# A change to a kernel

A Trainium2 kernel in raw Bass. Each change is traced through the code before it is run; then its result is given, and at the end why.

## The inputs

From the reference program:

~~~python
kernel_name = 'mk_metaformer_d1_conv_nchw96_r4_876c02'
~~~

The reference program's inputs, by name, type and shape:

~~~text
x: float32 [8, 24, 64, 64]
L0_ffn_W1: float32 [96, 24]
L0_ffn_b1: float32 [96]
L0_ffn_W2: float32 [24, 96]
L0_ffn_b2: float32 [24]
~~~

## The kernel

This version passes the check below.

~~~python
import math
from contextlib import ExitStack
from types import SimpleNamespace
import concourse.bass as bass
from concourse import mybir
ALU = mybir.AluOpType
AX_X = mybir.AxisListType.X
AX_XY = mybir.AxisListType.XY
I32 = mybir.dt.int32
ACT = mybir.ActivationFunctionType
F32 = mybir.dt.float32
F16 = mybir.dt.float16
E5M2 = mybir.dt.float8e5
U16 = mybir.dt.uint16
BF16 = mybir.dt.bfloat16
P = 128
B, C, H, W = 8, 24, 64, 64
HIDDEN = 4 * C
HALVES = 2
PIX = B * H * W // P // HALVES
GROUPS = 4
GPIX = PIX // GROUPS
Q = 4
J = GPIX // Q
JP = J // 2
CQ = C * Q
TILES = Q * HIDDEN // P
NG = HALVES * GROUPS
UNITS = 4
UG = NG // UNITS
UPIX = PIX * HALVES // UNITS
SLABS = 2
CB = 2
CS = C // SLABS
QUAD = 32
QUADS = P // QUAD
S_MIN, S_MAX, ALPHA = 1, 5, 5.0
BASE_CUT = [0.5 + math.log(k / (8 - k)) / ALPHA for k in (1, 3, 5, 7)]
ADJ_CUT = [0.5 - math.log(3) / ALPHA, 0.5 + math.log(3) / ALPHA]
NEWTON = 4
EPS_MAG = 1e-6
EPS_V = 1e-6
FLAT = 8e-7
EPS_LN_C = 1e-6
EPS_LN_T = 1e-5
NY = 3
NH = 2
NZ = 2
WARM = 10
ADD_ON_VECTOR = [6, 7]
ADD_ON_POOL = [n for n in range(NG) if n not in ADD_ON_VECTOR]
def metaformer_block(nc, x, consts, w1, b1, w2, b2, out):
    with ExitStack() as ctx:
        def sb(name, shape, dt):
            return ctx.enter_context(nc.sbuf_tensor(name, shape, dt))
        def pb(name, shape, dt):
            return ctx.enter_context(nc.psum_tensor(name, shape, dt))
        def sem(name):
            return ctx.enter_context(nc.semaphore(name))
        X = sb("X", [P, NG, C, GPIX], F32)
        D = sb("D", [P, NG, C, GPIX], F32)
        F = sb("F", [P, NG, C, GPIX], F32)
        SQ = sb("SQ", [P, SLABS, UG, CS * GPIX], F32)
        CST = sb("CST", [P, consts.shape[1]], F32)
        ident = CST[:, 0:P]
        v_flat = CST[:, P:P + PIX]
        mask1 = CST[0:CQ, P + PIX:P + PIX + Q]
        mask2 = CST[:, P + PIX + Q:P + PIX + Q + TILES * Q]
        w1f = sb("w1f", [CQ, HIDDEN], F32)
        w2f = sb("w2f", [P, TILES, C], F32)
        b1f = sb("b1f", [P, TILES], F32)
        b2f = sb("b2f", [P, CQ], F32)
        w1q = sb("w1q", [CQ, Q, HIDDEN], E5M2)
        w2q = sb("w2q", [P, TILES, C, Q], E5M2)
        b1e = sb("b1e", [P, TILES], E5M2)
        b2e = sb("b2e", [P, CQ], E5M2)
        b1q = sb("b1q", [P, TILES], F32)
        b2q = sb("b2q", [P, CQ], F16)
        identq = sb("identq", [P, P], BF16)
        warm = sb("warm", [P, 512], BF16)
        eps0 = sb("eps0", [P, 1], F32)
        epsc = sb("epsc", [P, 1], F32)
        epst = sb("epst", [P, 1], F32)
        fac = sb("fac", [P, HALVES, PIX], F32)
        vinv = sb("vinv", [P, PIX], F32)
        xg = sb("xg", [P, HALVES, PIX], F32)
        quad = sb("quad", [P, QUAD], F32)
        peak = sb("peak", [QUAD, P], F32)
        peak1 = sb("peak1", [QUAD, 1], F32)
        uneven = sb("uneven", [QUAD, 1], I32)
        quad_t = sb("quad_t", [P, QUAD], F32)
        quad_r = sb("quad_r", [P, 1], F32)
        spread = sb("spread", [P, QUAD], F32)
        turned = sb("turned", [P, PIX], F32)
        pad_a = sb("pad_a", [P, 2, W + 2], F32)
        pad_b = sb("pad_b", [P, 2, W + 2], F32)
        flat_a = sb("flat_a", [P, 2, W], F32)
        flat_b = sb("flat_b", [P, 2, W], F32)
        root = sb("root", [P, 2, W], F32)
        rng = sb("rng", [P, 1], F32)
        rinv = sb("rinv", [P, 1], F32)
        quarter = sb("quarter", [P, 4], F32)
        base = sb("base", [P, 4], F32)
        stride = sb("stride", [P, W, 8], F32)
        hit = sb("hit", [P, W, 8], F32)
        left = sb("left", [P, 1, 8], F32)
        m = sb("m", [P, UNITS, UPIX], F32)
        xsum = sb("xsum", [P, UNITS, UPIX], F32)
        res = sb("res", [P, UNITS, UPIX], F32)
        var = sb("var", [P, UNITS, UPIX], F32)
        std = sb("std", [P, UNITS, UPIX], F32)
        r = sb("r", [P, UNITS, UPIX], F32)
        a = sb("a", [P, UNITS, UPIX], F32)
        k = sb("k", [P, UNITS, UPIX], F32)
        k2 = sb("k2", [P, UNITS, UPIX], F32)
        std2 = sb("std2", [P, UNITS, UPIX], F32)
        g = sb("g", [P, UNITS, UPIX], F32)
        XQ = sb("XQ", [P, 2, JP, CQ, 2], E5M2)
        XT = sb("XT", [CQ, 2, JP * P], BF16)
        Y16 = sb("Y16", [P, NY, J * P], F16)
        H16 = sb("H16", [P, NH, J * P], F16)
        HQ = sb("HQ", [P, 2, TILES, J * P], U16)
        Z1 = sb("Z1", [P, 2, J, CQ], F16)
        Z2 = sb("Z2", [P, NZ, J, CQ], F16)
        pH = pb("pH", [P, 2, J * P], F32)
        pT = pb("pT", [P, JP * P], BF16)
        pY = pb("pY", [P, 2, 512], F32)
        pS = pb("pS", [P, 2, UG, CB, GPIX], F32)
        s_x = [[sem(f"s_x{u}{i}") for i in range(SLABS)] for u in range(UNITS)]
        s_cst = sem("s_cst")
        s_w = sem("s_w")
        s_idq = sem("s_idq")
        s_wq = sem("s_wq")
        s_warm = sem("s_warm")
        s_eps = sem("s_eps")
        s_sum = sem("s_sum")
        s_mean = sem("s_mean")
        s_d = sem("s_d")
        s_sq = sem("s_sq")
        s_ssq = sem("s_ssq")
        s_var = sem("s_var")
        s_std = sem("s_std")
        s_flag = sem("s_flag")
        s_link = sem("s_link")
        s_again = sem("s_again")
        s_gen = [sem(f"s_gen{h}") for h in range(HALVES)]
        def pass_semaphores(i):
            return SimpleNamespace(
                a=sem(f"s_a{i}"), v2=sem(f"s_v2{i}"), std2=sem(f"s_std2{i}"), g=sem(f"s_g{i}"),
                ad=sem(f"s_ad{i}"), xad=[sem(f"s_xad{i}{n}") for n in range(NG)],
                xq=sem(f"s_xq{i}"), t=sem(f"s_t{i}"), xt=sem(f"s_xt{i}"), h=sem(f"s_h{i}"),
                y16=sem(f"s_y16{i}"), h16=sem(f"s_h16{i}"), hq=sem(f"s_hq{i}"),
                y=sem(f"s_y{i}"), z1=sem(f"s_z1{i}"), z2=sem(f"s_z2{i}"),
                res=sem(f"s_res{i}"), resv=sem(f"s_resv{i}"), out=sem(f"s_out{i}"))
        flat_pass, uneven_pass = pass_semaphores(0), pass_semaphores(1)
        def is_uneven(eng):
            eng.wait_ge(s_flag, 1)
            return eng.value_load(uneven[0:1, :]) != 0
        def result_ready(eng, s, n):
            if n in ADD_ON_VECTOR:
                eng.wait_ge(s.resv, ADD_ON_VECTOR.index(n) + 1)
            else:
                eng.wait_ge(s.res, ADD_ON_POOL.index(n) + 1)
        block = ctx.enter_context(nc.Block())
        @block.sync
        def _(sp):
            def store(s):
                for n in range(NG):
                    result_ready(sp, s, n)
                    sp.dma_start(out[n], F[:, n]).then_inc(s.out, 16)
            sp.dma_start(CST[:, 0:P], consts[:, 0:P]).then_inc(s_cst, 16)
            for u in range(UNITS):
                for i in range(SLABS):
                    sp.dma_start(X[:, u * UG:(u + 1) * UG, i * CS:(i + 1) * CS, :],
                                 x[u * UG:(u + 1) * UG, :, i * CS:(i + 1) * CS, :].rearrange("n p c s -> p n (c s)")
                                 ).then_inc(s_x[u][i], 16)
            store(flat_pass)
            uneven_map = is_uneven(sp)
            sp.wait_ge(flat_pass.out, 16 * NG)
            with sp.If(uneven_map):
                store(uneven_pass)
                sp.wait_ge(uneven_pass.out, 16 * NG)
        @block.gpsimd
        def _(pool):
            def add_conv(s, n):
                if n % UG == 0:
                    pool.wait_ge(s.a, n // UG + 1)
                pool.wait_ge(s_d, SLABS * (n // UG + 1))
                au = a[:, n // UG].rearrange("p (g s) -> p g s", g=UG)[:, n % UG, None, :].broadcast_to([P, C, GPIX])
                nc.gpsimd.tensor_tensor(F[:, n], D[:, n], au, ALU.mult).then_inc(s.ad, 1)
                pool.wait_ge(s.ad, n + 1)
                pool.dma_start(F[:, n], X[:, n], accum_op=ALU.add).then_inc(s.xad[n], 16)
            def add_ffn(s, n):
                pool.wait_ge(s.xad[n], 16)
                pool.wait_ge(s.z2, n + 1)
                fv = F[:, n].rearrange("p c (q j) -> p (c q) j", j=J)
                nc.gpsimd.tensor_tensor(fv, fv, Z2[:, n % NZ].rearrange("p j k -> p k j"), ALU.add).then_inc(s.res, 1)
            def residual(s):
                for n in range(NG + 1):
                    if n < NG:
                        add_conv(s, n)
                    if n >= 1 and n - 1 in ADD_ON_POOL:
                        add_ffn(s, n - 1)
            nc.gpsimd.memset(eps0[:], 1.0).then_inc(s_eps, 1)
            nc.gpsimd.memset(epsc[:], EPS_LN_C).then_inc(s_eps, 1)
            nc.gpsimd.memset(epst[:], EPS_LN_T).then_inc(s_eps, 1)
            residual(flat_pass)
            uneven_map = is_uneven(pool)
            with pool.If(uneven_map):
                pool.wait_ge(flat_pass.out, 16 * NG)
                residual(uneven_pass)
        @block.scalar
        def _(act):
            def square(u, i):
                act.wait_ge(s_d, u * SLABS + i + 1)
                if u >= 1:
                    act.wait_ge(s_ssq, u)
                nc.scalar.activation(SQ[:, i], D[:, u * UG:(u + 1) * UG, i * CS:(i + 1) * CS, :]
                                     .rearrange("p g c s -> p g (c s)"), ACT.Square).then_inc(s_sq, 1)
            def root(u):
                act.wait_ge(s_var, u + 1)
                nc.scalar.activation(std[:, u], var[:, u], ACT.Sqrt, bias=epsc[:], scale=1.0 / C).then_inc(s_std, 1)
            def root2(s, u):
                act.wait_ge(s.v2, u + 1)
                nc.scalar.activation(std2[:, u], k2[:, u], ACT.Sqrt, bias=epst[:], scale=1.0 / C).then_inc(s.std2, 1)
            def first_layer_out(s, u):
                act.wait_ge(s.h, u + 1)
                if u >= NY:
                    act.wait_ge(s.h16, u - NY + 1)
                nc.scalar.activation(Y16[:, u % NY], pH[:, u % 2], ACT.Copy).then_inc(s.y16, 1)
            def second_layer_out(s, n):
                act.wait_ge(s.y, n + 1)
                if n >= 2:
                    act.wait_ge(s.z2, n - 1)
                nc.scalar.activation(Z1[:, n % 2].rearrange("p (a j) k -> p a (j k)", a=2),
                                     pY[:, :, 0:J // 2 * CQ], ACT.Copy).then_inc(s.z1, 1)
            def groups(s, first):
                if first:
                    for i in range(SLABS):
                        square(0, i)
                    root(0)
                root2(s, 0)
                for n in range(NG):
                    u = n // UG
                    for t in range(TILES):
                        if u + 1 < UNITS and n % UG == 1 and t == 0 and first:
                            root(u + 1)
                        first_layer_out(s, n * TILES + t)
                        if u + 1 < UNITS and n % UG == 1 and t == 0:
                            root2(s, u + 1)
                        if t == 0 and n >= 1:
                            second_layer_out(s, n - 1)
                        if u + 1 < UNITS:
                            if first and n % UG == 0 and t >= 1:
                                square(u + 1, t - 1)
                second_layer_out(s, NG - 1)
            act.dma_start(w1f[:], w1).then_inc(s_w, 16)
            act.dma_start(w2f[:], w2).then_inc(s_w, 16)
            act.dma_start(b1f[:], b1).then_inc(s_w, 16)
            act.dma_start(b2f[:], b2).then_inc(s_w, 16)
            act.dma_start(CST[:, P:], consts[:, P:]).then_inc(s_w, 16)
            act.wait_ge(s_eps, 3)
            nc.scalar.activation(eps0[:], eps0[:], ACT.Sqrt)
            groups(flat_pass, True)
            uneven_map = is_uneven(act)
            with act.If(uneven_map):
                groups(uneven_pass, False)
        @block.tensor
        def _(pe):
            def channel_sum(u, i):
                pe.wait_ge(s_x[u][i], 16)
                if u >= 1:
                    pe.wait_ge(s_var, u)
                for c in range(i * CS, (i + 1) * CS, CB):
                    last = nc.tensor.matmul(pS[:, 0], ident, X[:, u * UG:(u + 1) * UG, c:c + CB, :],
                                            start=(c == 0), stop=(c == C - CB))
                if i == SLABS - 1:
                    last.then_inc(s_sum, 1)
            def square_sum(u, i):
                pe.wait_ge(s_sq, u * SLABS + i + 1)
                if i == 0:
                    pe.wait_ge(s_mean, u + 1)
                for c in range(0, CS, CB):
                    last = nc.tensor.matmul(pS[:, 1], ident, SQ[:, i, :, c * GPIX:(c + CB) * GPIX],
                                            start=(i == 0 and c == 0), stop=(i == SLABS - 1 and c == CS - CB))
                if i == SLABS - 1:
                    last.then_inc(s_ssq, 1)
            def transpose_group(s, n):
                pe.wait_ge(s.xq, n + 1)
                if n >= 1:
                    pe.wait_ge(s.xt, n)
                for j in range(JP):
                    last = nc.tensor.transpose(pT[0:CQ, j * P:(j + 1) * P],
                                               XQ[:, n % 2, j].rearrange("p k b -> p (k b)").bitcast(BF16), identq[:])
                last.then_inc(s.t, 1)
            def first_layer(s, n, t):
                u = n * TILES + t
                if t == 0:
                    pe.wait_ge(s.xt, n + 1)
                if u >= 2:
                    pe.wait_ge(s.y16, u - 1)
                for b in range(2):
                    last = nc.tensor.matmul(pH[:, u % 2, b * 512:(b + 1) * 512],
                                            w1q[:].rearrange("k q n -> k (q n)")[:, t * P:(t + 1) * P],
                                            XT[:, n % 2].bitcast(E5M2)[:, b::2],
                                            start=True, stop=True)
                last.then_inc(s.h, 1)
            def second_layer(s, n):
                pe.wait_ge(s.hq, (n + 1) * TILES)
                if n >= 1:
                    pe.wait_ge(s.z1, n)
                for j in range(J):
                    for t in range(TILES):
                        last = nc.tensor.matmul(pY[:, j // (J // 2), j % (J // 2) * CQ:(j % (J // 2) + 1) * CQ],
                                                HQ[:, n % 2, t, j * P:(j + 1) * P].bitcast(E5M2)[:, 0::2],
                                                w2q[:, t].rearrange("p c q -> p (c q)"),
                                                start=(t == 0), stop=(t == TILES - 1))
                last.then_inc(s.y, 1)
            def groups(s, first):
                if first:
                    for i in range(SLABS):
                        channel_sum(0, i)
                    for i in range(SLABS):
                        square_sum(0, i)
                    pe.wait_ge(s_idq, 1)
                    pe.wait_ge(s_wq, 1)
                    for i in range(SLABS):
                        channel_sum(1, i)
                transpose_group(s, 0)
                for t in range(TILES):
                    first_layer(s, 0, t)
                for n in range(NG):
                    u = n // UG
                    if n + 1 < NG:
                        transpose_group(s, n + 1)
                        first_layer(s, n + 1, 0)
                        first_layer(s, n + 1, 1)
                    second_layer(s, n)
                    if first and n % UG == 0 and u + 1 < UNITS:
                        for i in range(SLABS):
                            square_sum(u + 1, i)
                    if n + 1 < NG:
                        first_layer(s, n + 1, 2)
                    if first and n % UG == 1 and u + 2 < UNITS:
                        for i in range(SLABS):
                            channel_sum(u + 2, i)
            pe.wait_ge(s_warm, 1)
            for i in range(WARM):
                nc.tensor.matmul(pY[:, i % 2], warm[:, 0:P], warm[:], start=True, stop=True)
            pe.wait_ge(s_cst, 16)
            groups(flat_pass, True)
            uneven_map = is_uneven(pe)
            with pe.If(uneven_map):
                groups(uneven_pass, False)
        @block.vector
        def _(dve):
            count = [0]
            def link(ins):
                count[0] += 1
                ins.then_inc(s_link, 1)
                dve.wait_ge(s_link, count[0])
            def mean(u):
                dve.wait_ge(s_sum, u + 1)
                nc.vector.tensor_reduce(xsum[:, u], pS[:, 0].rearrange("p g c s -> p g s c"),
                                        AX_X, ALU.add).then_inc(s_mean, 1)
                dve.wait_ge(s_mean, u + 1)
                link(nc.vector.tensor_scalar(m[:, u], xsum[:, u], 1.0 / C, None, ALU.mult))
            def centre(u, i):
                mb = m[:, u].rearrange("p (g s) -> p g s", g=UG)[:, :, None, :].broadcast_to([P, UG, CS, GPIX])
                nc.vector.tensor_tensor(D[:, u * UG:(u + 1) * UG, i * CS:(i + 1) * CS, :],
                                        X[:, u * UG:(u + 1) * UG, i * CS:(i + 1) * CS, :],
                                        mb, ALU.subtract).then_inc(s_d, 1)
            def unevenness(u):
                xu = xg[:, u // 2, u % 2 * UPIX:(u % 2 + 1) * UPIX]
                link(nc.vector.scalar_tensor_tensor(res[:, u], m[:, u], -float(C), xsum[:, u], ALU.mult, ALU.add))
                link(nc.vector.tensor_tensor(xu, res[:, u], r[:, u], ALU.mult))
                link(nc.vector.tensor_reduce(quad[:, u:u + 1], xu, AX_X, ALU.max, apply_absolute_value=True))
            def flag():
                for q in range(QUADS):
                    last = nc.vector.transpose(peak[:, q * QUAD:(q + 1) * QUAD], quad[q * QUAD:(q + 1) * QUAD, :])
                link(last)
                link(nc.vector.tensor_reduce(peak1[:], peak[:], AX_X, ALU.max))
                link(nc.vector.memset(peak[:], 0.0))
                link(nc.vector.tensor_copy(peak[:, 0:1], peak1[:]))
                link(nc.vector.transpose(peak[:, QUAD:2 * QUAD], peak[:, 0:QUAD]))
                link(nc.vector.tensor_reduce(peak1[:], peak[:, QUAD:2 * QUAD], AX_X, ALU.max))
                nc.vector.tensor_scalar(uneven[0:1, :], peak1[0:1, :], C * FLAT, None, ALU.is_gt).then_inc(s_flag, 1)
            def image_spread(step, op):
                step(nc.vector.transpose(quad_t[:], quad[:]))
                step(nc.vector.tensor_reduce(quad_r[:], quad_t[:], AX_X, op))
                step(nc.vector.tensor_copy(quad_t[:], quad_r[:].broadcast_to([P, QUAD])))
                step(nc.vector.transpose(spread[:], quad_t[:]))
            def to_columns(step, out, rows):
                step(nc.vector.transpose(turned[:], rows))
                step(nc.vector.tensor_copy(out.rearrange("p k (i r) -> p r k i", r=2),
                                           turned[:].rearrange("p (r k i) -> p r k i", r=2, k=2)))
            def to_rows(step, out, columns):
                step(nc.vector.tensor_copy(turned[:].rearrange("p (r k i) -> p r k i", r=2, k=2),
                                           columns.rearrange("p k (i r) -> p r k i", r=2)))
                step(nc.vector.transpose(out, turned[:]))
            def visit_factor(step, h, v):
                step(nc.vector.tensor_scalar(vinv[:], v, EPS_V, None, ALU.add))
                step(nc.vector.reciprocal(vinv[:], vinv[:]))
                step(nc.vector.tensor_tensor(fac[:, h], v, vinv[:], ALU.mult))
            def uneven_visits(h):
                done = [0]
                def step(ins):
                    done[0] += 1
                    ins.then_inc(s_gen[h], 1)
                    dve.wait_ge(s_gen[h], done[0])
                tt, ts, stt = nc.vector.tensor_tensor, nc.vector.tensor_scalar, nc.vector.scalar_tensor_tensor
                for buf in (pad_a, pad_b):
                    step(nc.vector.memset(buf[:], 0.0))
                step(ts(pad_a[:, :, 1:W + 1], xg[:, h].rearrange("p (r w) -> p r w", r=2), 1.0 / C, None, ALU.mult))
                step(tt(flat_a[:], pad_a[:, :, 0:W], pad_a[:, :, 2:W + 2], ALU.subtract))
                step(stt(flat_b[:], pad_a[:, :, 1:W + 1], 2.0, pad_a[:, :, 0:W], ALU.mult, ALU.add))
                step(tt(flat_b[:], flat_b[:], pad_a[:, :, 2:W + 2], ALU.add))
                to_columns(step, pad_a[:, :, 1:H + 1], flat_a[:].rearrange("p r w -> p (r w)"))
                to_columns(step, pad_b[:, :, 1:H + 1], flat_b[:].rearrange("p r w -> p (r w)"))
                step(nc.vector.memset(pad_a[:, :, 0:1], 0.0))
                step(stt(flat_a[:], pad_a[:, :, 1:H + 1], 2.0, pad_a[:, :, 0:H], ALU.mult, ALU.add))
                step(tt(flat_a[:], flat_a[:], pad_a[:, :, 2:H + 2], ALU.add))
                step(tt(flat_b[:], pad_b[:, :, 0:H], pad_b[:, :, 2:H + 2], ALU.subtract))
                step(tt(flat_a[:], flat_a[:], flat_a[:], ALU.mult))
                step(tt(flat_b[:], flat_b[:], flat_b[:], ALU.mult))
                step(tt(flat_a[:], flat_a[:], flat_b[:], ALU.add))
                step(ts(flat_a[:], flat_a[:], EPS_MAG, None, ALU.add))
                step(nc.vector.tensor_single_scalar(root[:].bitcast(I32), flat_a[:].bitcast(I32), 1,
                                                    ALU.logical_shift_right))
                step(ts(root[:].bitcast(I32), root[:].bitcast(I32), float(0x1FBD1E00), None, ALU.add))
                for _ in range(NEWTON):
                    step(nc.vector.reciprocal(flat_b[:], root[:]))
                    step(tt(flat_b[:], flat_b[:], flat_a[:], ALU.mult))
                    step(tt(root[:], root[:], flat_b[:], ALU.add))
                    step(ts(root[:], root[:], 0.5, None, ALU.mult))
                step(nc.vector.tensor_reduce(quad[:, 0:1], root[:], AX_XY, ALU.max))
                step(nc.vector.tensor_reduce(quad[:, 1:2], root[:], AX_XY, ALU.min))
                step(ts(quad[:, 1:2], quad[:, 1:2], -1.0, None, ALU.mult))
                image_spread(step, ALU.max)
                step(tt(rng[:], spread[:, 0:1], spread[:, 1:2], ALU.add))
                step(ts(rinv[:], rng[:], EPS_MAG, None, ALU.add))
                step(nc.vector.reciprocal(rinv[:], rinv[:]))
                step(ts(rng[:], rng[:], 0.0, None, ALU.is_gt))
                step(tt(rinv[:], rinv[:], rng[:], ALU.mult))
                step(nc.vector.memset(pad_a[:], 0.0))
                step(ts(pad_a[:, :, 1:H + 1], root[:], spread[:, 1:2], rinv[:], ALU.add, ALU.mult))
                step(nc.vector.tensor_reduce(quad[:, 0:4].rearrange("p (k l) -> p k l", k=2),
                                             pad_a[:, :, 1:H + 1].rearrange("p k (l i) -> p k l i", l=2),
                                             AX_X, ALU.add))
                image_spread(step, ALU.add)
                step(nc.vector.memset(quad[:], 0.0))
                step(ts(quarter[:].rearrange("p (l k) -> p l k", l=2), spread[:, 0:4].rearrange("p (k l) -> p l k", k=2),
                        4.0 / (H * W), None, ALU.mult))
                step(ts(base[:], quarter[:], BASE_CUT[0], 1.0, ALU.is_lt, ALU.add))
                for cut, op in zip(BASE_CUT[1:], (ALU.is_le, ALU.is_lt, ALU.is_le)):
                    step(stt(base[:], quarter[:], cut, base[:], op, ALU.add))
                step(tt(flat_a[:], pad_a[:, :, 0:H], pad_a[:, :, 1:H + 1], ALU.add))
                step(tt(flat_a[:], flat_a[:], pad_a[:, :, 2:H + 2], ALU.add))
                step(nc.vector.memset(pad_b[:], 0.0))
                to_rows(step, flat_b[:].rearrange("p r w -> p (r w)"), flat_a[:])
                step(nc.vector.tensor_copy(pad_b[:, :, 1:W + 1], flat_b[:]))
                step(tt(flat_a[:], pad_b[:, :, 0:W], pad_b[:, :, 1:W + 1], ALU.add))
                step(tt(flat_a[:], flat_a[:], pad_b[:, :, 2:W + 2], ALU.add))
                step(ts(flat_a[:], flat_a[:], 1.0 / 9.0, None, ALU.mult))
                step(ts(flat_b[:], flat_a[:], ADJ_CUT[0], -1.0, ALU.is_lt, ALU.mult))
                step(stt(flat_b[:], flat_a[:], ADJ_CUT[1], flat_b[:], ALU.is_gt, ALU.add))
                to_columns(step, flat_a[:], flat_b[:].rearrange("p r w -> p (r w)"))
                for d, adj in enumerate((flat_b, flat_b, flat_a, flat_a)):
                    walk = stride[:, :, 2 * d:2 * d + 2].rearrange("p l k -> p k l")
                    if d % 2:
                        walk = walk[:, :, ::-1]
                    step(ts(walk, adj[:], base[:, d:d + 1], float(S_MIN), ALU.add, ALU.max))
                step(ts(stride[:], stride[:], float(S_MAX), None, ALU.min))
                step(nc.vector.memset(left[:], 0.0))
                at = done[0]
                with dve.Fori(0, W) as pos:
                    dve.wait_ge(s_gen[h], 2 * pos + at)
                    stt(hit[:, bass.ds(pos, 1), :], left[:], 0.0, stride[:, bass.ds(pos, 1), :],
                        ALU.is_equal, ALU.mult).then_inc(s_gen[h], 1)
                    dve.wait_ge(s_gen[h], 2 * pos + at + 1)
                    stt(left[:], left[:], -1.0, hit[:, bass.ds(pos, 1), :], ALU.add, ALU.add).then_inc(s_gen[h], 1)
                done[0] += 2 * W
                dve.wait_ge(s_gen[h], done[0])
                step(ts(hit[:], hit[:], 0.0, None, ALU.is_gt))
                way = [hit[:, :, 2 * d:2 * d + 2].rearrange("p l k -> p k l") for d in range(4)]
                step(tt(flat_a[:], way[2], way[3][:, :, ::-1], ALU.add))
                to_rows(step, flat_b[:].rearrange("p r w -> p (r w)"), flat_a[:])
                step(tt(flat_b[:], flat_b[:], way[0], ALU.add))
                step(tt(flat_b[:], flat_b[:], way[1][:, :, ::-1], ALU.add))
                visit_factor(step, h, flat_b[:].rearrange("p r w -> p (r w)"))
            def inverse_std(u):
                dve.wait_ge(s_ssq, u + 1)
                nc.vector.tensor_reduce(var[:, u], pS[:, 1].rearrange("p g c s -> p g s c"),
                                        AX_X, ALU.add).then_inc(s_var, 1)
                dve.wait_ge(s_std, u + 1)
                link(nc.vector.reciprocal(r[:, u], std[:, u]))
            def factors(s, chain, u):
                fu = fac[:, u // 2, u % 2 * UPIX:(u % 2 + 1) * UPIX]
                nc.vector.tensor_tensor(a[:, u], fu, r[:, u], ALU.mult).then_inc(s.a, 1)
                dve.wait_ge(s.a, u + 1)
                chain(nc.vector.tensor_scalar(k[:, u], a[:, u], 1.0, None, ALU.add))
                chain(nc.vector.tensor_tensor(k2[:, u], k[:, u], k[:, u], ALU.mult))
                nc.vector.tensor_tensor(k2[:, u], k2[:, u], var[:, u], ALU.mult).then_inc(s.v2, 1)
            def factors2(s, chain, u):
                dve.wait_ge(s.std2, u + 1)
                chain(nc.vector.reciprocal(std2[:, u], std2[:, u]))
                nc.vector.tensor_tensor(g[:, u], k[:, u], std2[:, u], ALU.mult).then_inc(s.g, 1)
                dve.wait_ge(s.g, u + 1)
            def quantize(s, n):
                u, i = divmod(n, UG)
                if n >= 2:
                    dve.wait_ge(s.t, n - 1)
                dv = D[:, n].rearrange("p c (k j) -> p c k j", j=JP)
                gv = g[:, u, i * GPIX:(i + 1) * GPIX].rearrange("p (k j) -> p k j", j=JP)[:, None].broadcast_to([P, C, 2 * Q, JP])
                ov = XQ[:, n % 2].rearrange("p j (c q) b -> p c (q b) j", q=Q)
                nc.vector.tensor_tensor(ov, dv, gv, ALU.mult, saturate=False).then_inc(s.xq, 1)
            def transposed_out(s, n):
                dve.wait_ge(s.t, n + 1)
                if n >= 2:
                    dve.wait_ge(s.h, (n - 1) * TILES)
                nc.vector.tensor_copy(XT[:, n % 2], pT[0:CQ]).then_inc(s.xt, 1)
            def bias_relu(s, u):
                dve.wait_ge(s.y16, u + 1)
                if u >= NH:
                    dve.wait_ge(s.hq, u - NH + 1)
                nc.vector.tensor_scalar(H16[:, u % NH], Y16[:, u % NY], b1q[:, u % TILES:u % TILES + 1], 0.0,
                                        ALU.add, ALU.max).then_inc(s.h16, 1)
            def quantize_hidden(s, u):
                n, t = divmod(u, TILES)
                dve.wait_ge(s.h16, u + 1)
                if n >= 2:
                    dve.wait_ge(s.y, n - 1)
                nc.vector.tensor_scalar(HQ[:, n % 2, t], H16[:, u % NH].bitcast(U16), 1.0 / 256, None,
                                        ALU.mult).then_inc(s.hq, 1)
            def second_bias(s, n):
                dve.wait_ge(s.z1, n + 1)
                if n >= NZ:
                    result_ready(dve, s, n - NZ)
                nc.vector.tensor_tensor(Z2[:, n % NZ], Z1[:, n % 2], b2q[:, None, :].broadcast_to([P, J, CQ]),
                                        ALU.add).then_inc(s.z2, 1)
                if n in ADD_ON_VECTOR:
                    dve.wait_ge(s.z2, n + 1)
                    dve.wait_ge(s.xad[n], 16)
                    fv = F[:, n].rearrange("p c (q j) -> p (c q) j", j=J)
                    nc.vector.tensor_tensor(fv, fv, Z2[:, n % NZ].rearrange("p j k -> p k j"),
                                            ALU.add).then_inc(s.resv, 1)
            def groups(s, chain, first):
                if first:
                    inverse_std(0)
                factors(s, chain, 0)
                factors2(s, chain, 0)
                quantize(s, 0)
                quantize(s, 1)
                transposed_out(s, 0)
                if first:
                    unevenness(0)
                    mean(1)
                for n in range(NG):
                    u = n // UG
                    stats = u + 1 < UNITS
                    for t in range(TILES):
                        if first and stats and n % UG == 0 and t < SLABS:
                            centre(u + 1, t)
                        if stats and n % UG == 1 and t == 0:
                            if first:
                                inverse_std(u + 1)
                            factors(s, chain, u + 1)
                        bias_relu(s, n * TILES + t)
                        quantize_hidden(s, n * TILES + t)
                        if t == 0:
                            if stats and n % UG == 1:
                                factors2(s, chain, u + 1)
                                quantize(s, n + 1)
                            if n + 1 < NG:
                                transposed_out(s, n + 1)
                            if n >= 1:
                                second_bias(s, n - 1)
                        if t == 1 and n % UG == 1 and stats:
                            quantize(s, n + 2)
                    if first and n % UG == 1 and stats:
                        unevenness(u + 1)
                        if u + 2 < UNITS:
                            mean(u + 2)
                    if first and n == NG - 2:
                        flag()
                second_bias(s, NG - 1)
            nc.vector.memset(warm[:], 0.0).then_inc(s_warm, 1)
            dve.wait_ge(s_cst, 16)
            nc.vector.tensor_copy(identq[:], ident).then_inc(s_idq, 1)
            link(nc.vector.memset(quad[:], 0.0))
            mean(0)
            for i in range(SLABS):
                centre(0, i)
            dve.wait_ge(s_w, 80)
            for h in range(HALVES):
                visit_factor(link, h, v_flat)
            link(nc.vector.tensor_copy(b1e[:], b1f[:], saturate=False))
            link(nc.vector.tensor_copy(b2e[:], b2f[:], saturate=False))
            link(nc.vector.tensor_copy(b1q[:], b1e[:]))
            link(nc.vector.tensor_copy(b2q[:], b2e[:]))
            nc.vector.tensor_tensor(w1q[:], w1f[:, None, :].broadcast_to([CQ, Q, HIDDEN]),
                                    mask1[:, :, None].broadcast_to([CQ, Q, HIDDEN]), ALU.mult, saturate=False)
            for t in range(TILES):
                last = nc.vector.tensor_tensor(w2q[:, t], w2f[:, t, :, None].broadcast_to([P, C, Q]),
                                               mask2[:, None, t * Q:(t + 1) * Q].broadcast_to([P, C, Q]), ALU.mult,
                                               saturate=False)
            last.then_inc(s_wq, 1)
            groups(flat_pass, link, True)
            uneven_map = is_uneven(dve)
            with dve.If(uneven_map):
                dve.wait_ge(flat_pass.ad, NG)
                for n in range(NG):
                    result_ready(dve, flat_pass, n)
                for h in range(HALVES):
                    uneven_visits(h)
                again = [0]
                def chain(ins):
                    again[0] += 1
                    ins.then_inc(s_again, 1)
                    dve.wait_ge(s_again, again[0])
                groups(uneven_pass, chain, False)
def constants():
    import numpy as np
    ident = np.eye(P, dtype=np.float32)
    i = np.arange(H)
    hits = (i % 4 == 0).astype(np.float32) + ((H - 1 - i) % 4 == 0)
    v = hits[:, None] + hits[None, :]
    v = np.tile(v.reshape(32, PIX), (4, 1))
    mask1 = np.zeros((P, Q), np.float32)
    mask1[:CQ] = np.arange(CQ)[:, None] % Q == np.arange(Q)
    rows = np.arange(TILES)[None, :] * P + np.arange(P)[:, None]
    mask2 = (rows[:, :, None] // HIDDEN == np.arange(Q)).reshape(P, TILES * Q)
    return np.concatenate([ident, v, mask1, mask2], axis=1).astype(np.float32)
def kernel(x, L0_ffn_W1, L0_ffn_b1, L0_ffn_W2, L0_ffn_b2):
    import numpy as np
    import concourse.bacc as bacc
    from concourse.bass_utils import run_bass_kernel_spmd
    xs = np.asarray(x).reshape(HALVES, 4, C, 32, GROUPS, GPIX).transpose(0, 4, 1, 3, 2, 5)
    arrays = {
        "in_x": np.ascontiguousarray(xs.reshape(NG, P, C, GPIX)),
        "in_consts": constants(),
        "in_w1": np.ascontiguousarray(np.repeat(np.asarray(L0_ffn_W1).T, Q, axis=0)),
        "in_b1": np.ascontiguousarray(np.tile(np.asarray(L0_ffn_b1), Q).reshape(TILES, P).T),
        "in_w2": np.ascontiguousarray(np.tile(np.asarray(L0_ffn_W2).T, (Q, 1)).reshape(TILES, P, C).transpose(1, 0, 2)),
        "in_b2": np.ascontiguousarray(np.tile(np.repeat(np.asarray(L0_ffn_b2), Q), (P, 1))),
    }
    nc = bacc.Bacc("TRN2", target_bir_lowering=False, num_devices=1)
    args = [nc.dram_tensor(name, a.shape, mybir.dt.from_np(a.dtype), kind="ExternalInput").ap()
            for name, a in arrays.items()]
    out = nc.dram_tensor("out", (NG, P, C, GPIX), F32, kind="ExternalOutput").ap()
    metaformer_block(nc, *args, out)
    got = run_bass_kernel_spmd(nc, [arrays], core_ids=[0]).results[0]["out"]
    got = got.reshape(HALVES, GROUPS, 4, 32, C, GPIX).transpose(0, 2, 4, 3, 1, 5)
    return np.ascontiguousarray(got.reshape(B, C, H, W))
~~~

## The check

Each version is built for the chip and then run in the instruction-level simulator with its race detector on. The run must end, and the outputs must be finite and agree with the reference within bounds. A version can fail by a data race, a semaphore race, a deadlock, NaN or inf, wrong values, a read of memory that it has not written, or a refusal by the build. The simulator fills memory that was never written with NaN and refuses most reads of bytes that still belong to an earlier tile.

## Change 1, to the kernel above

~~~diff
--- before.py
+++ after.py
@@ -240,19 +240,22 @@
                         square(0, i)
                     root(0)
                 root2(s, 0)
+                if first:
+                    for i in range(SLABS):
+                        square(1, i)
                 for n in range(NG):
-                    u = n // UG
+                    rooted, squared = n // UG + 1, n // UG + 2
                     for t in range(TILES):
-                        if u + 1 < UNITS and n % UG == 1 and t == 0 and first:
-                            root(u + 1)
                         first_layer_out(s, n * TILES + t)
-                        if u + 1 < UNITS and n % UG == 1 and t == 0:
-                            root2(s, u + 1)
+                        if n % UG == 0 and rooted < UNITS:
+                            if first and t == 0:
+                                root(rooted)
+                            if t == 1:
+                                root2(s, rooted)
                         if t == 0 and n >= 1:
                             second_layer_out(s, n - 1)
-                        if u + 1 < UNITS:
-                            if first and n % UG == 0 and t >= 1:
-                                square(u + 1, t - 1)
+                        if first and n % UG == 1 and squared < UNITS and t >= 1:
+                            square(squared, t - 1)
                 second_layer_out(s, NG - 1)
             act.dma_start(w1f[:], w1).then_inc(s_w, 16)
             act.dma_start(w2f[:], w2).then_inc(s_w, 16)
@@ -330,20 +333,20 @@
                 for t in range(TILES):
                     first_layer(s, 0, t)
                 for n in range(NG):
-                    u = n // UG
+                    finished, started = n // UG + 1, n // UG + 2
+                    if first and n % UG == 0 and finished < UNITS:
+                        for i in range(SLABS):
+                            square_sum(finished, i)
                     if n + 1 < NG:
                         transpose_group(s, n + 1)
                         first_layer(s, n + 1, 0)
                         first_layer(s, n + 1, 1)
                     second_layer(s, n)
-                    if first and n % UG == 0 and u + 1 < UNITS:
+                    if first and n % UG == 0 and started < UNITS:
                         for i in range(SLABS):
-                            square_sum(u + 1, i)
+                            channel_sum(started, i)
                     if n + 1 < NG:
                         first_layer(s, n + 1, 2)
-                    if first and n % UG == 1 and u + 2 < UNITS:
-                        for i in range(SLABS):
-                            channel_sum(u + 2, i)
             pe.wait_ge(s_warm, 1)
             for i in range(WARM):
                 nc.tensor.matmul(pY[:, i % 2], warm[:, 0:P], warm[:], start=True, stop=True)
@@ -550,37 +553,41 @@
                 factors(s, chain, 0)
                 factors2(s, chain, 0)
                 quantize(s, 0)
-                quantize(s, 1)
+                if first:
+                    mean(1)
+                    centre(1, 0)
                 transposed_out(s, 0)
                 if first:
+                    centre(1, 1)
+                quantize(s, 1)
+                if first:
                     unevenness(0)
-                    mean(1)
                 for n in range(NG):
-                    u = n // UG
-                    stats = u + 1 < UNITS
+                    finished, started = n // UG + 1, n // UG + 2
                     for t in range(TILES):
-                        if first and stats and n % UG == 0 and t < SLABS:
-                            centre(u + 1, t)
-                        if stats and n % UG == 1 and t == 0:
-                            if first:
-                                inverse_std(u + 1)
-                            factors(s, chain, u + 1)
+                        if n % UG == 0 and finished < UNITS:
+                            if first and t == 0:
+                                inverse_std(finished)
+                            if t == 1:
+                                factors(s, chain, finished)
+                        if first and n % UG == 1 and started < UNITS and t == 0:
+                            mean(started)
                         bias_relu(s, n * TILES + t)
                         quantize_hidden(s, n * TILES + t)
                         if t == 0:
-                            if stats and n % UG == 1:
-                                factors2(s, chain, u + 1)
-                                quantize(s, n + 1)
                             if n + 1 < NG:
                                 transposed_out(s, n + 1)
                             if n >= 1:
                                 second_bias(s, n - 1)
-                        if t == 1 and n % UG == 1 and stats:
-                            quantize(s, n + 2)
-                    if first and n % UG == 1 and stats:
-                        unevenness(u + 1)
-                        if u + 2 < UNITS:
-                            mean(u + 2)
+                        if first and n % UG == 1 and started < UNITS and t < SLABS:
+                            centre(started, t)
+                    if n % UG == 0 and finished < UNITS:
+                        factors2(s, chain, finished)
+                        quantize(s, n + 2)
+                        if first:
+                            unevenness(finished)
+                    if n % UG == 1 and n + 2 < NG:
+                        quantize(s, n + 2)
                     if first and n == NG - 2:
                         flag()
                 second_bias(s, NG - 1)
~~~

### Trace

Step 1. Hunks in order.
- ACT `groups`: adds `square(1, i)` before the loop. `root(rooted)` and `root2` move to even n at t=0 and t=1, and `square(squared, t - 1)` moves to odd n. Touches SQ, std, std2, s_sq, s_std, s.std2.
- PE `groups`: `square_sum(finished)` moves to the head of even n and `channel_sum(started)` to after `second_layer` of even n. Touches pS, s_sum, s_ssq.
- DVE prologue: `mean(1)` and `centre(1, *)` now sit around `transposed_out(0)`, with `quantize(1)` after them.
- DVE loop: `inverse_std`, `factors`, `factors2` and `unevenness` run in even n, `mean` and `centre` in odd n. `quantize(n + 2)` ends each n. Touches m, xsum, D, var, r, XQ, quad.

Step 2. Constants: GPIX=32, J=8, JP=4, TILES=3, NG=8, UG=2, UNITS=4, SLABS=2. pS holds 2·2·2·32 fp32 = 1 KiB, so `pS[:, 0]` and `pS[:, 1]` share one bank. pH takes 4 banks, pT 1, pY 2, pS 1: 8 in all, unchanged.

Step 3. Do the two kinds of sum still alternate in that bank? A `start` matmul clears the written bits of the whole bank in its quadrants (the Trainium skill, PSUM page), so interleaved groups would lose sums. PE order: cs0, ss0, cs1; n=0 gives ss1 then cs2; n=2 gives ss2 then cs3; n=4 gives ss3 with started=4 excluded; n=6 has finished=4, excluded. Strictly alternating. `pe.wait_ge(s_mean, u + 1)` puts ss(u) behind the DVE read of cs(u), and `pe.wait_ge(s_var, u)` puts cs(u) behind the read of ss(u-1). Neither interleaving nor a bank collision is possible.

Step 4. Is SQ overwritten too early by the hoisted `square(1, i)`? It waits s_d ≥ 3 and 4 and `act.wait_ge(s_ssq, u)` = 1, raised by the last ss0 matmul. square(2) waits s_ssq ≥ 2 and square(3) waits 3. Each slab's former reader is finished. The s_d order is centre(0,0), (0,1), (1,0), (1,1), (2,0) and so on, matching `u * SLABS + i + 1`.

Step 5. Prologue deadlock? PE: cs1 needs s_var ≥ 1, given by inverse_std(0), whose s_std ≥ 1 comes from root(0), ahead of the new squares. root2(0) needs v2 ≥ 1 from factors(0). DVE then runs factors2(0), quantize(0), mean(1) on s_sum ≥ 2, centre(1,0). transposed_out(0) needs s.t ≥ 1: T0 needs only xq ≥ 1. Then centre(1,1), quantize(1), unevenness(0). ACT clears square(1,0) and square(1,1) and reaches first_layer_out(0). No ring here.

Step 6. n=0. DVE stops in inverse_std(1) on s_ssq ≥ 2 before bias_relu(0). PE must get past FL(0,2), which has u=2 and waits y16 ≥ 1. ACT issues first_layer_out(0) before `root(rooted)`, so y16=1 is there. ss1 needs s_sq ≥ 4 and s_mean ≥ 2, both given. Then var(1), root(1), s_std=2, r(1).
DVE bias_relu(0), then transposed_out(1) on t ≥ 2: T1 needs xq ≥ 2 and xt ≥ 1, met. ACT: FLO(1), then root2(1) on v2 ≥ 2, which DVE factors(1) at t=1 gives without needing FLO(2). FLO(2) follows; FL(1,1), u=4, needs y16 ≥ 3. SL0 needs hq ≥ 3, reached at t=2. factors2(1) finds std2=2; quantize(2) needs t ≥ 1.

Step 7. n=1. DVE mean(2) waits s_sum ≥ 3 before bias_relu(3). PE: FL(1,0) needs y16 ≥ 2 and xt ≥ 2, FL(1,1) y16 ≥ 3, SL0 hq ≥ 3, cs2 s_var ≥ 2. All were met during n=0. FL(1,2), u=5, needs y16 ≥ 4: FLO(3) needs h16 ≥ 1. transposed_out(2) needs t ≥ 3 (T2 with xq ≥ 3, done) and h ≥ 3. second_bias(0) needs z1=1, from SLO(0) at ACT t=0. centre(2,0) then frees square(2,0), which stands after FLO(4), so bias_relu(4) has its y16=5. centre(2,1) precedes bias_relu(5), and FLO(5) precedes square(2,1). It moves on.

Step 8. Middle trip n=2. DVE inverse_std(2) waits s_ssq ≥ 3. PE before ss2: FL(2,1) needs y16 ≥ 6, SL1 hq ≥ 6 and z1 ≥ 1, FL(2,2), u=8, needs y16 ≥ 7. FLO(6) is ahead of root(2); its h16 ≥ 4 is already 6. ss2 runs with s_sq=6 and s_mean=3. Later, T3 needs xq ≥ 4 from quantize(3) at the end of n=1. cs3 needs s_var ≥ 3, present.

Step 9. n=3 and n=4. mean(3) needs SL2 (hq ≥ 9, z1 ≥ 2, the latter from SLO(1) in ACT n=2) and then cs3. T4 needs xq ≥ 5 from quantize(4) at the end of n=2. At n=4 ss3 follows FL(4,2), u=14, y16 ≥ 13: FLO(12) wants h16 ≥ 10 and has 12. For the last trips quantize(6) ends n=4 and quantize(7) ends n=5, waiting t ≥ 5 and 6; n=7 would ask for 9 and is excluded. T7 at PE n=6 finds xq=8.

Step 10. Could Pool close a ring? second_bias(2) at n=3 needs res ≥ 1: add_ffn(0) sits after add_conv(1). second_bias(5) at n=6 needs res ≥ 4: add_ffn(3) sits after add_conv(4), a ≥ 3 and s_d ≥ 6, given by n=2. second_bias(7) needs res ≥ 6 behind add_conv(6), a ≥ 4 from n=4. Every one is supplied earlier.

Step 11. Same-engine read after write on DVE is not safe by queue order alone (the Trainium skill, VectorE page). quantize(2) reads D written by centre(1, *) on the same engine; what orders them? `dve.wait_ge(s_ssq, u + 1)` with u=1 follows ss1, which follows square(1, *), which waited s_d ≥ 4. D[:, 4:6] and D[:, 6:8] are covered by s_ssq ≥ 3 and 4. quantize(1) reads unit 0, covered by s_ssq ≥ 1. centre(1,0) reads m behind `link`. factors(1) reads r behind `link` and var behind s_std. mean writes per-unit slices, so unevenness(0) after mean(1) still reads unit 0.

Step 12. Rings of slots: XQ reuse waits s.t ≥ n-1, XT reuse waits h ≥ 3(n-1), pT reuse waits xt ≥ n. Those waits are inside the helpers and kept. unevenness(3) ends n=4, ahead of flag() at n=6, so quad[:, 0:4] is complete.

Step 13. Second pass: no squares or roots. factors(1) at n=0, t=1 gives v2=2 for root2(1), after transposed_out(1), whose T1 needs xq ≥ 2 from the prologue. The rewrite of k2 follows flat std2 waits, and of `a` follows `dve.wait_ge(flat_pass.ad, NG)`. Order 0..7 for quantize holds too.

Step 14. Weighing: no fault was found on any engine. The riskiest new access is the square sum into the shared pS bank at the head of even n while DVE stands in inverse_std before bias_relu; `first_layer_out` ahead of `root(rooted)` prevents the ring and `pe.wait_ge(s_mean, u + 1)` protects the bank. The forecast is that the version passes.

Verdict before the run: it passes the check (chance of passing: 95 in 100).

### Result

The version passed the check.

## Why change 1 passed

A near version deadlocked:

~~~text
DeadlockException: Deadlock detected!
simulate(): machine quiescent with 12 timeline(s) still parked — deadlock:
  Core 0: DVE waits for PE, PE waits for DVE.
  The program has branches, so an instruction said to be still to come may never run.
  Core 0: DVE is stuck at I-1346 (TensorReduce, kernel.py:496): s_ssq (Sem118) is 1 and must be >= 2. PE I-565 (Matmult, kernel.py:287) would add 1, but comes 17 instructions after I-545, where PE is stuck; 2 more instructions would add to it.
[cut]
~~~

From that version to this one:

~~~diff
--- before.py
+++ after.py
@@ -335,11 +335,11 @@
                 for n in range(NG):
                     finished, started = n // UG + 1, n // UG + 2
+                    if first and n % UG == 0 and finished < UNITS:
+                        for i in range(SLABS):
+                            square_sum(finished, i)
                     if n + 1 < NG:
                         transpose_group(s, n + 1)
                         first_layer(s, n + 1, 0)
                         first_layer(s, n + 1, 1)
-                    if first and n % UG == 0 and finished < UNITS:
-                        for i in range(SLABS):
-                            square_sum(finished, i)
                     second_layer(s, n)
                     if first and n % UG == 0 and started < UNITS:
~~~

At the head of even n, DVE enters `inverse_std(finished)` before `bias_relu` and `transposed_out(n + 1)`. It therefore waits for `s_ssq` while PE's later work still needs DVE.

This version issues `square_sum(finished, i)` before `transpose_group(s, n + 1)` and `first_layer(s, n + 1, 0)`. At n=0, PE has to pass only `first_layer(s, 0, 2)`, which needs y16 at 1. ACT supplies that with `first_layer_out` ahead of `root(rooted)`. The squares need `s_d` 3 and 4, already given in the prologue.

The near version put the same sum after `first_layer(s, n + 1, 1)`. `first_layer(s, 1, 0)` waits `pe.wait_ge(s.xt, n + 1)`, that is xt at 2, and `transposed_out(1)` raises it only after `inverse_std(1)`. The message shows DVE at `s_ssq` 1, needing 2, and PE stuck 17 instructions before the increment, waiting for DVE. That PE wait is likely the xt one, since the message does not name its semaphore.

The deciding rule comes from the code: each engine's waits block its own later instructions. The shared pS bank stays ordered by the `s_mean` and `s_var` waits.

On a chip. No chip run of this version is shown, and a pass in the simulator leaves that open.

The trace in hindsight. The forecast was right. Step 6 decided it: PE needs only y16 at 1 before the square sum, and DVE has nothing further to supply. Steps 8 and 9 repeat this for units 2 and 3 with counts that hold.
Step 1, "`quantize(n + 2)` ends each n", is false: it runs in n=0 to 5 only, as step 9 in effect applies, and in the first pass `unevenness(finished)` follows it in n=0, 2 and 4.
Step 14, "`first_layer_out` ahead of `root(rooted)` prevents the ring", is true for the square sum at the head of even n, which that step names, but that order is not enough by itself. The PE diff shown leaves that ACT order alone, and the near version still deadlocked; the square sum must also precede `first_layer(s, n + 1, 0)` with its xt wait. For the path that ran, the pass settles the doubts about rings and races, in the simulator only.

To carry over. When a wait on a statistic moves ahead of a consumer engine's regular work, check that the producer issues that statistic before any instruction waiting for that later work, counting each semaphore at the first trip.
